# A change to a kernel

A Trainium2 kernel in raw Bass. Each change is traced through the code before it is run; then its result is given, and at the end why.

## The inputs

From the reference program:

~~~python
kernel_name = 'mk_adj_ffn_d1_adj_r2_63d396'
~~~

The reference program's inputs, by name, type and shape:

~~~text
x: float32 [8, 1024, 128]
adj: int32 [8, 1024, 1024]
L0_gnn_W: float32 [256, 128]
L0_gnn_b: float32 [128]
L0_ffn_route_id: int32 [64]
L0_ffn_Wi: float32 [256, 128]
L0_ffn_bi: float32 [256]
L0_ffn_Wr: float32 [2, 16, 256, 256]
L0_ffn_br: float32 [2, 16, 256]
L0_ffn_Ws: float32 [2, 1, 256, 256]
L0_ffn_bs: float32 [2, 1, 256]
L0_ffn_Wo: float32 [128, 256]
L0_ffn_bo: float32 [128]
~~~

## The kernel

This version passes the check below. Parts that the changes do not touch are left out, as marked.

~~~python
from contextlib import ExitStack
import concourse.bass as bass
from concourse import mybir
F32 = mybir.dt.float32
BF16 = mybir.dt.bfloat16
I32 = mybir.dt.int32
ALU = mybir.AluOpType
ACT = mybir.ActivationFunctionType
AX_X = mybir.AxisListType.X
P = 128
TOPK = 25
ROUNDS = 4
EPS = 1e-5
NEG_BIG = -3.0e38
HUBS = 2
CHUNKS = 2
POS = 10
GROUPS = [(0, 1), (1, 1), (2, 2), (4, 2), (6, 2)]
SPLITS = 3
def gnn_ffn_program(nc, x, adj, gnn_W, gnn_b, route_id, Wi, bi, Wr, br, Ws, bs, Wo, bo, out):
    B, N, C = x.shape
    IT = N // P
    T = B * IT
    TT = IT - HUBS
    CW = TT * P // CHUNKS
    HID = Wi.shape[0]
    HC = HID // P
    L, NE = Wr.shape[0], Wr.shape[1]
    E1 = NE + 1
    NB = L * NE + L + 1
    NG = len(GROUPS)
    TABROW = N + 1
    WROW = HC * HID + HC
    NW = L * E1
    ZROWS = 16
    ZEROS = B * N // (P * ZROWS) + 1
    CONSTS = NG + 8
    RANK_AT = {7: [0, 1, 2], 8: [3, 4, 5], 9: [6, 7]}
    assert POS == CHUNKS * NG and HC == 2 and L == 2
    x_t = x.rearrange("b (t p) c -> b p t c", p=P)
    adj_t = adj.rearrange("b (t p) n -> (b t) p n", p=P)
    out_t = out.rearrange("b (t p) c -> b p t c", p=P)
    out_rows = out.rearrange("b (t p) c -> (b t) p c", p=P)
    table = nc.dram_tensor("feature_table", [B * TABROW, C], F32, kind="Internal").ap()
    table_b = table.rearrange("(b r) c -> b r c", b=B)
    folded = nc.dram_tensor("folded_weights", [L * E1, P, WROW], F32, kind="Internal").ap()
    wr_t = Wr.rearrange("l e (j p) d -> (l e) p j d", p=P)
    ws_t = Ws.rearrange("l s (j p) d -> (l s) p j d", p=P)
    with ExitStack() as ctx:
        def sb(name, shape, dt=F32):
            return ctx.enter_context(nc.sbuf_tensor(name, shape, dt))
        def pb(name, shape, dt=F32):
            return ctx.enter_context(nc.psum_tensor(name, shape, dt))
        def sem(name):
            return ctx.enter_context(nc.semaphore(name))
        ident = sb("ident", [P, P])
        identb = sb("identb", [P, P], BF16)
        before = sb("before", [P, P], BF16)
# ... lines 59 to 61 left out
        down = sb("down", [P, N])
# ... lines 63 to 66 left out
        bo_row = sb("bo_row", [1, C])
        wiT = sb("wiT", [P, HID])
        woT = sb("woT", [P, HC, C])
        wsI = sb("wsI", [P, L, HC * HID])
        biasT = sb("biasT", [P, HC, NB])
        bias = sb("bias", [P, E1, L, HC])
        route_f = sb("route_f", [1, 2, T])
# ... lines 74 to 82 left out
        newton = sb("newton", [P, 2, IT])
# ... lines 84 to 86 left out
        adj_sb = sb("adj_sb", [P, 4, N], I32)
        mask = sb("mask", [P, 2, N], BF16)
        at = sb("at", [P, IT, TT * P], BF16)
        rank = sb("rank", [P, 2, IT, TT * P], BF16)
        onehot = sb("onehot", [P, 2, 2, CW], BF16)
        acc = sb("acc", [P, 2, CW])
        aggT = sb("aggT", [P, TT * P])
        most = sb("most", [NG + 1, B * TT])
        most_any = sb("most_any", [NG + 1, 1])
# ... lines 96 to 99 left out
        score = sb("score", [P, HUBS, N])
# ... lines 101 to 109 left out
        x1 = sb("x1", [P, IT, C])
# ... lines 111 to 115 left out
        h0T = xnT
        hT = sb("hT", [P, 2, HC, IT, P])
        wst = sb("wst", [P, IT, WROW])
        y = h0
        w_in = xnf[:, :, :].rearrange("p t c -> p (t c)").rearrange("p (a j d) -> p a j d", a=2, j=HC)
        wi_in = xnT[:, 0:HC, :]
        wo_in = xnT[:, HC:2 * HC, :].rearrange("p a c -> p (a c)")
        bias_in = xnT[0:NB, 2 * HC:3 * HC, :].rearrange("p a c -> p (a c)")
        NIN = 2
        NST = 4
        slot_ps = [pb(f"slot_ps{i}", [P, 512]) for i in range(2)]
        prep_ps = [pb(f"prep_ps{i}", [P, 1024], BF16) for i in range(2)]
        ffn_ps = [pb(f"ffn_ps{i}", [P, 512]) for i in range(4)]
        prep_f = [p[:, :].bitcast(F32) for p in prep_ps]
        s_memset = sem("s_memset")
        s_const = sem("s_const")
# ... lines 132 to 147 left out
        s_adj = [sem(f"s_adj{i}") for i in range(4)]
        s_scored = sem("s_scored")
        s_mask = sem("s_mask")
# ... lines 151 to 156 left out
        s_onehot = sem("s_onehot")
        s_slot = sem("s_slot")
        s_max = sem("s_max")
        s_agg = sem("s_agg")
        s_idx = sem("s_idx")
        s_gath = sem("s_gath")
        s_hubred = sem("s_hubred")
# ... lines 164 to 172 left out
        s_h0c = sem("s_h0c")
        s_in = sem("s_in")
        s_inr = sem("s_inr")
# ... lines 176 to 204 left out
        def rounds(eng, body):
            body(0, 0, True, False, False)
            body(1, 1, True, True, False)
            body(2, 0, True, True, True)
            body(3, 1, True, True, True)
            with eng.Fori(2, B // 2) as q:
                body(q * 2, 0, True, True, True)
                body(q * 2 + 1, 1, True, True, True)
            body(B, 0, False, True, True)
            body(B + 1, 1, False, False, True)
        def again(eng, body):
# ... lines 216 to 221 left out
            with eng.If(some_over > 0):
                with eng.Fori(0, B) as b:
                    with eng.Fori(0, TT) as i:
                        is_over = eng.value_load(over[NG:NG + 1, bass.ds(b * TT + i, 1)], min_val=0, max_val=1)
                        with eng.If(is_over > 0):
                            eng.reg_add(one, one, 1)
                            eng.reg_add(dma, dma, 16)
                            body(b * IT + HUBS + i, b, one, dma)
        def some(t, n=1):
            return slice(t, t + n) if isinstance(t, int) else bass.ds(t, n)
        def weights_of(s, n):
            if not isinstance(s, int) or s > 1:
                return []
            return [m for m in range(2 * (POS * s + n), 2 * (POS * s + n) + 2) if m < NW]
        def matrix(m):
            return (m, NE) if m < L else ((m - L) // NE, (m - L) % NE)
        @block.sync
        def _(sp):
            def load_x(first, many, signal):
                for b in range(first, first + many):
                    sp.dma_start(xs[:, b * IT:(b + 1) * IT, :], x_t[b]).then_inc(s_x[signal], 16)
            load_x(0, 1, 0)
            for a in range(4):
                sp.dma_start(adj_sb[:, a, :], adj_t[(a + HUBS) % IT]).then_inc(s_adj[a], 16)
            sp.dma_start(wi_in, Wi.rearrange("(j p) d -> p j d", p=P)).then_inc(s_small, 16)
            sp.dma_start(wo_in, Wo).then_inc(s_small, 16)
            sp.dma_start(bias_in[0:L * NE], br.rearrange("l e h -> (l e) h")).then_inc(s_small, 16)
            sp.dma_start(bias_in[L * NE:L * NE + L], bs.rearrange("l s h -> (l s) h")).then_inc(s_small, 16)
            sp.dma_start(bias_in[NB - 1:NB], bi.rearrange("(a n) -> a n", a=1)).then_inc(s_small, 16)
            sp.dma_start(gw[:, :, :], gnn_W.rearrange("(j p) d -> p j d", p=P)).then_inc(s_small, 16)
            sp.dma_start(gb[:, :], gnn_b.rearrange("(a n) -> a n", a=1)).then_inc(s_small, 16)
# ... lines 253 to 259 left out
            def round_(s, even, prep, slots, ffn):
                k = s - 2
                for n in range(POS):
                    if ffn and n == 0:
                        for i in range(IT):
                            e = sp.value_load(route[0:1, some(k * IT + i)], min_val=0, max_val=NE)
                            if i == 0 and not (isinstance(s, int) and s == 2):
                                sp.wait_ge(s_r[1], k * IT)
                            sp.dma_start(wst[:, i, :], folded[bass.ds(e, 1)].rearrange("a p w -> (a p) w")
                                         ).then_inc(s_w[i], 16)
                    if prep and n < IT and not (isinstance(s, int) and s == 0 and n < 4):
                        if n >= 4:
                            sp.wait_ge(s_mask, s * TT + n - 3)
                        elif n < 2:
                            sp.wait_ge(s_mask, s * TT + n - 1)
                        else:
                            sp.wait_ge(s_scored, s * HUBS + n - 3)
                        sp.dma_start(adj_sb[:, n % 4, :], adj_t[some(s * IT + (n + HUBS) % IT)].rearrange(
                            "a p n -> (a p) n") if not isinstance(s, int) else adj_t[s * IT + (n + HUBS) % IT]
                                     ).then_inc(s_adj[n % 4], 16)
                    if prep and n == 2:
                        if isinstance(s, int) and s == 0:
                            sp.wait_ge(s_zero, 16 * ZEROS)
                        sp.wait_ge(s_xn, s + 1)
                        sp.dma_start(table_b[some(s), 0:N, :].rearrange("a (t p) c -> (a p) t c", p=P), xn[:, :, :]
                                     ).then_inc(s_tab[even], 16)
                    for m in weights_of(s, n):
                        if m + NIN < NW:
                            sp.wait_ge(s_wT, m + 2)
                            sp.dma_start(w_in[:, m % NIN], ws_t[m + NIN] if m + NIN < L else wr_t[m + NIN - L]
                                         ).then_inc(s_wload[m % NIN], 16)
                    if ffn and n == 6:
                        for i in range(IT):
                            e = sp.value_load(route[0:1, some(k * IT + i)], min_val=0, max_val=NE)
                            sp.wait_ge(s_r[0], k * IT + i + 1)
                            sp.dma_start(wst[:, i, :], folded[bass.ds(e + E1, 1)].rearrange("a p w -> (a p) w")
                                         ).then_inc(s_w[i], 16)
            def all_rounds(s, even, prep, slots, ffn):
                round_(s, even, prep, slots, ffn)
                if isinstance(s, int) and s == 1:
                    sp.wait_ge(s_route, 1)
                    for i in range(NST):
                        sp.wait_ge(s_wstore[i], 16 * len(range(i, NW, NST)))
# ... lines 303 to 305 left out
            def tile_again(t, b, one, dma):
                sp.dma_start(adj_sb[:, 0, :], adj_t[bass.ds(t, 1)].rearrange("a p n -> (a p) n")).then_inc(r_adj, 16)
                e = sp.value_load(route[0:1, bass.ds(t, 1)], min_val=0, max_val=NE)
                for l in range(L):
                    sp.dma_start(wst[:, l, :], folded[bass.ds(e + l * E1, 1)].rearrange("a p w -> (a p) w")
                                 ).then_inc(r_w[l], 16)
                sp.wait_ge(s_const, CONSTS)
                sp.wait_ge(r_y, one)
                sp.dma_start(out_rows[bass.ds(t, 1)].rearrange("a p c -> (a p) c"), y[:, 0, :]).then_inc(r_stored, 16)
                sp.wait_ge(s_const, CONSTS)
                sp.wait_ge(r_stored, dma)
# ... lines 317 to 352 left out
            def first_rest(par):
                pool.reg_add(split_graphs, split_graphs, 1)
                pool.wait_ge(s_const, CONSTS)
                pool.wait_ge(s_hi, split_graphs)
                pool.tensor_tensor(rest[:, :, :], xn[:, :, :], xsplit[:, par, 0],
                                   ALU.subtract).then_inc(s_rest, 1)
            def second_rest(par):
                pool.wait_ge(s_const, CONSTS)
                pool.wait_ge(s_mid, split_graphs)
                pool.tensor_tensor(xsplit[:, par, 2], rest[:, :, :], xsplit[:, par, 1],
                                   ALU.subtract).then_inc(s_split, 1)
# ... lines 364 to 394 left out
            def tile_again(t, b, one, dma):
                pool.wait_ge(s_const, CONSTS)
                pool.wait_ge(r_idx, one)
                for j in range(TOPK):
                    pool.indirect_dma_start(gath[:, j, :], None, table,
                                            bass.IndirectOffsetOnAxis(ap=idx[:, 0, j:j + 1], axis=0)
                                            ).then_inc(r_gath, 16)
            again(pool, tile_again)
        @block.scalar
        def _(act):
            act.wait_ge(s_const, CONSTS)
            def round_(s, even, prep, slots, ffn):
                k = s - 2
                for n in range(POS):
                    for m in weights_of(s, n):
                        l, e = matrix(m)
                        act.wait_ge(s_wfold, m + 1)
                        act.dma_start(folded[l * E1 + e], wst[:, m % NST, :]).then_inc(s_wstore[m % NST], 16)
                    if prep:
                        if n < TT:
                            act.wait_ge(s_adj[n % 4], 32 * s + 16 * (n // 4 + 1))
                            if n >= 2 or not (isinstance(s, int) and s == 0):
                                act.wait_ge(s_tr, s * TT + n - 1)
                            act.activation(mask[:, n % 2, :], adj_sb[:, n % 4, :], ACT.Sign).then_inc(s_mask, 1)
                        if n == 0:
                            act.wait_ge(s_var1, s + 1)
                            act.activation(std[:, :], mv[:, :, 1], ACT.Sqrt).then_inc(s_std1, 1)
                        if n == 2:
                            act.wait_ge(s_xn, s + 1)
                            if ffn:
                                act.wait_ge(s_agg, CHUNKS * (s - 1))
                            act.activation(xsplit[:, even, 0], xn[:, :, :], ACT.Copy).then_inc(s_hi, 1)
                        if n == 4:
                            act.wait_ge(s_rest, s + 1)
                            act.activation(xsplit[:, even, 1], rest[:, :, :], ACT.Copy).then_inc(s_mid, 1)
                    if ffn:
                        if n == 0:
                            for g in range(3):
                                act.wait_ge(s_nT, 3 * k + g + 1)
                                if g < 2:
                                    act.activation(xnT[:, 4 * g:4 * g + 4, :].rearrange("p t c -> p (t c)"),
                                                   ffn_ps[g][:, :], ACT.Copy).then_inc(s_nTc, 1)
                                else:
                                    act.activation(hubT[:, :, :].rearrange("p t c -> p (t c)"),
                                                   ffn_ps[2][:, 0:HUBS * C], ACT.Copy).then_inc(s_nTc, 1)
                        if n == 2:
                            act.wait_ge(s_var2, k + 1)
                            act.activation(std2[:, :], mv2[:, :, 1], ACT.Sqrt).then_inc(s_std2, 1)
                        if n == 3:
                            for g in range(2):
                                act.wait_ge(s_h0T, 2 * k + g + 1)
                                act.activation(h0T[:, 4 * g:4 * g + 4, :].rearrange("p t c -> p (t c)"),
                                               ffn_ps[g][:, :], ACT.Copy).then_inc(s_h0c, 1)
                        if n == 4:
                            for g in range(2):
                                act.wait_ge(s_in, 2 * k + g + 1)
                                for j in range(HC):
                                    ins = act.activation(hT[:, 0, j, 4 * g:4 * g + 4, :].rearrange("p t c -> p (t c)"),
                                                         ffn_ps[2 * (1 - g) + j][:, :], ACT.Relu,
                                                         bias=biasT[:, j, NB - 1:NB])
                                ins.then_inc(s_inr, 1)
                        if n in (5, 7):
                            l = (n - 5) // 2
                            for i in range(IT):
                                act.wait_ge(s_l[l], k * IT + i + 1)
                                for j in range(HC):
                                    c0 = (i // 4) * HID + j * P
                                    ins = act.activation(hT[:, 1 - l, j, i, :], ffn_ps[i % 4][:, c0:c0 + P],
                                                         ACT.Relu, bias=wst[:, i, HC * HID + j:HC * HID + j + 1])
                                ins.then_inc(s_r[l], 1)
                    if prep:
                        if n < TT:
                            act.wait_ge(s_tr, s * TT + n + 1)
                            if n == 0 and not (isinstance(s, int) and s == 0):
                                act.wait_ge(s_rank, 2 * IT * s)
# ... lines 470 to 472 left out
                        for jt in RANK_AT.get(n, []):
                            for c in range(CHUNKS):
                                act.wait_ge(s_rank, 2 * IT * s + 2 * jt + c + 1)
                                if jt == 0 and c == 0 and ffn:
                                    act.wait_ge(s_agg, CHUNKS * (s - 1))
                                act.activation(rank[:, even, jt, c * CW:(c + 1) * CW], prep_f[c][:, 0:CW],
                                               ACT.Copy, bias=-255.0).then_inc(s_q, 1)
                    if ffn and n == POS - 1:
                        for g in range(2):
                            act.wait_ge(s_y, k * 2 + g + 1)
                            act.dma_start(out_t[some(k), :, 4 * g:4 * g + 4, :].rearrange("a p t c -> (a p) t c"),
                                          y[:, 4 * g:4 * g + 4, :]).then_inc(s_out[g], 16)
                    if slots and n == POS - 1:
# ... lines 486 to 489 left out
                        for i in range(IT):
                            t = some((s - 1) * IT + i)
                            ins = act.activation(xnf[:, i, :], xs[:, t, :].rearrange("p a c -> p (a c)"),
                                                 ACT.Identity, bias=shift1[:, t], scale=rstd1[:, t])
                        ins.then_inc(s_xnf, 1)
            rounds(act, round_)
            def tile_again(t, b, one, dma):
# ... lines 497 to 526 left out
        def _(pe):
# ... lines 528 to 530 left out
            def slot(even, first, many, c, bank):
                pe.reg_add(slots_done, slots_done, 1)
                pe.wait_ge(s_onehot, slots_done)
                pe.wait_ge(s_max, slots_done)
                for j in range(many):
                    for p in range(SPLITS):
                        mm = pe.matmul(slot_ps[bank][:, 0:CW], xsplit[:, even, p, first + j, :],
                                       onehot[:, bank, j, :], start=(j == 0 and p == 0),
                                       stop=(j == many - 1 and p == SPLITS - 1))
                mm.then_inc(s_slot, 1)
            def round_(s, even, prep, slots, ffn):
                k = s - 2
                for n in range(POS):
# ... lines 544 to 564 left out
                    if ffn:
# ... lines 566 to 595 left out
                                                  ident[:, :])
                                if i % 4 == 3:
                                    mm.then_inc(s_h0T, 1)
                        if n == 4:
                            for g in range(2):
                                pe.wait_ge(s_h0c, 2 * k + 1 + g)
                                for j in range(HC):
                                    mm = pe.matmul(ffn_ps[2 * (1 - g) + j][:, :], wiT[:, j * P:(j + 1) * P],
                                                   h0T[:, 4 * g:4 * g + 4, :].rearrange("p t c -> p (t c)"),
                                                   start=True, stop=True)
                                mm.then_inc(s_in, 1)
                        if n in (5, 7):
                            l = (n - 5) // 2
                            if l == 0:
                                pe.wait_ge(s_inr, 2 * k + 2)
                            for i in range(IT):
                                pe.wait_ge(s_w[i], (k * L + l + 1) * 16)
                                if l == 1 and i == 0:
                                    pe.wait_ge(s_r[0], (k + 1) * IT)
# ... lines 615 to 620 left out
                                        mm = pe.matmul(ffn_ps[i % 4][:, c1:c1 + P], wst[:, i, c0:c0 + P],
                                                       hT[:, l, kc, i, :], start=(kc == 0), stop=(kc == HC - 1))
                                mm.then_inc(s_l[l], 1)
                        if n == 8:
                            pe.wait_ge(s_r[1], (k + 1) * IT)
                            for i in range(IT):
                                o = ffn_ps[i // 4][:, (i % 4) * P:(i % 4 + 1) * P]
# ... lines 628 to 632 left out
                    if slots:
# ... lines 634 to 639 left out
                        K = pe.value_load(pairs[g:g + 1, 1 - even, c:c + 1], min_val=2, max_val=(TOPK + 1) // 2)
# ... lines 641 to 677 left out
            def tile_again(t, b, one, dma):
# ... lines 679 to 710 left out
                for kc in range(HC):
                    pe.matmul(ffn_ps[3][:, 0:C], hT[:, 0, kc, 0, :], woT[:, kc, :], start=(kc == 0), stop=False)
                pe.matmul(ffn_ps[3][:, 0:C], ones_row[:, :], bo_row[:, :], start=False, stop=True).then_inc(r_o, 1)
            again(pe, tile_again)
        @block.vector
        def _(dve):
            def step(ins):
                dve.drain()
            slots_seen = dve.alloc_register("slots_seen")
            dve.reg_mov(slots_seen, 0)
            dve.wait_ge(s_const, CONSTS)
            dve.memset(acc[:, 0, 0:1], 0.0).then_inc(s_max, 1)
            dve.memset(acc[:, 1, 0:1], 0.0).then_inc(s_max, 1)
            def newton_rstd(out_r, v, sd, tmp):
                r, e = tmp[:, 0, :], tmp[:, 1, :]
                step(dve.reciprocal(r, sd))
                step(dve.tensor_tensor(e, r, r, ALU.mult))
                step(dve.tensor_tensor(e, e, v, ALU.mult))
                step(dve.tensor_scalar(e, e, -0.5, 1.5, ALU.mult, ALU.add))
                step(dve.tensor_tensor(out_r, r, e, ALU.mult))
            def one_hot(par, first, many, c, bank, r):
                dve.tensor_scalar(onehot[:, bank, 0:many, :], rank[:, par, first:first + many, c * CW:(c + 1) * CW],
                                  r, None, ALU.is_equal).then_inc(s_onehot, 1)
            def fold_slot(bank):
                dve.tensor_tensor(acc[:, bank, :], slot_ps[bank][:, 0:CW], acc[:, bank, :],
                                  ALU.max).then_inc(s_max, 1)
            def next_slot():
                dve.reg_add(slots_seen, slots_seen, 1)
                dve.wait_ge(s_slot, slots_seen)
            def round_(s, even, prep, slots, ffn):
                k = s - 2
                for n in range(POS):
                    c, g = n // NG, n % NG
                    par = 1 - even
                    if slots and n == 0:
                        dve.drain()
                        dve.memset(acc[:, :, :], 0.0)
                        dve.wait_ge(s_q, 2 * IT * (s - 1) + 2)
                        for bank in range(2):
                            one_hot(par, *GROUPS[0], 0, bank, ranks[:, bank:bank + 1])
                    if prep:
                        prepare(s, even, n)
                    for m in weights_of(s, n):
                        fold_weights(m)
                    if slots:
                        first, many = GROUPS[g]
                        if n == 0:
                            dve.wait_ge(s_const, CONSTS)
                            dve.wait_ge(s_pairs, s)
                        K = dve.value_load(pairs[g:g + 1, par, c:c + 1], min_val=2, max_val=(TOPK + 1) // 2)
                        with dve.Fori(1, K) as j:
                            for bank in range(2):
                                next_slot()
                                one_hot(par, first, many, c, bank, ranks[:, bass.ds(j * 2 + bank, 1)])
                                fold_slot(bank)
                        if n + 1 < NG:
                            dve.wait_ge(s_q, 2 * IT * (s - 1) + 2 * sum(GROUPS[g + 1]))
                        for bank in range(2):
                            next_slot()
                            if n + 1 < POS:
                                one_hot(par, *GROUPS[(n + 1) % NG], (n + 1) // NG, bank, ranks[:, bank:bank + 1])
                            fold_slot(bank)
                        if g == NG - 1:
                            dve.drain()
                            if ffn and c == 0:
                                dve.wait_ge(s_gnn, 2 * (s - 1))
                            dve.tensor_tensor(aggT[:, c * CW:(c + 1) * CW], acc[:, 0, :], acc[:, 1, :],
                                              ALU.max).then_inc(s_agg, 1)
                            if c < CHUNKS - 1:
                                dve.drain()
                                dve.memset(acc[:, :, :], 0.0)
                        if n in (4, 8):
                            reduce_hub(s, (n - 4) // 4, ffn)
                    if ffn:
                        finish(s, k, n)
            def prepare(s, even, n):
# ... lines 787 to 800 left out
                if n == 1:
# ... lines 802 to 813 left out
                    for i in range(IT):
                        t = some(s * IT + i)
                        ins = dve.tensor_scalar(xn[:, i, :], xs[:, t, :].rearrange("p a c -> p (a c)"), mean1[:, t],
                                                rstd1[:, t], ALU.subtract, ALU.mult)
                    ins.then_inc(s_xn, 1)
                if n == 7:
                    dve.wait_ge(s_cnt, s + 1)
# ... lines 821 to 827 left out
                    step(dve.tensor_scalar(mostc[:, 1, :], mostc[:, 0, :], 0.5, 0.25, ALU.mult, ALU.add))
                    dve.tensor_scalar(pairs[:, even, :], mostc[:, 1, :], 2.0, float((TOPK + 1) // 2), ALU.max,
                                      ALU.min).then_inc(s_pairs, 1)
                if n >= TT:
                    r = n - TT
                    for h in range(HUBS):
                        if r == 0:
                            a = TT + h
                            dve.wait_ge(s_adj[a % 4], 32 * s + 32)
                            dve.scalar_tensor_tensor(out=score[:, h, :], in0=adj_sb[:, a % 4, :], scalar=0.0,
                                                     in1=down[:, :], op0=ALU.not_equal,
                                                     op1=ALU.mult).then_inc(s_scored, 1)
                    dve.drain()
                    for h in range(HUBS):
                        dve.max(top[:, h, 8 * r:8 * r + 8], score[:, h, :])
# ... lines 843 to 846 left out
                    else:
                        dve.tensor_scalar(floor[:, :], top[:, :, TOPK], 0.0, NEG_BIG, ALU.is_gt, ALU.mult)
                        dve.tensor_scalar(idx[:, :, :], top[:, :, 0:TOPK], -1.0, base[:, some(s)],
                                          ALU.mult, ALU.add).then_inc(s_idx, HUBS)
            def reduce_hub(s, h, ffn):
                b = s - 1
                dve.wait_ge(s_gath, (b * HUBS + h + 1) * (16 * TOPK))
                dve.tensor_reduce(hub_max[:, :], gath[:, :, :].rearrange("p k c -> p c k"), AX_X,
                                  ALU.max).then_inc(s_hubred, 1)
                dve.drain()
                if ffn and h == 0:
                    dve.wait_ge(s_nT, 3 * (s - 1))
                dve.tensor_scalar(hub[:, h, :], hub_max[:, :], floor[:, h:h + 1], None, ALU.max).then_inc(s_hub, 1)
            def fold_weights(m):
                l, e = matrix(m)
                if m == 0:
                    dve.wait_ge(s_wT, 1)
                    dve.tensor_copy(wiT[:, :], ffn_ps[2][:, 0:HID])
                    dve.tensor_copy(woT[:, :, :].rearrange("p j n -> p (j n)"), ffn_ps[2][:, HID:HID + HC * C])
                    step(dve.tensor_copy(biasT[:, :, :].rearrange("p j n -> p (j n)"), ffn_ps[3][:, 0:HC * NB]))
                    for ll in range(L):
                        for j in range(HC):
                            shared = biasT[:, j, L * NE + ll:L * NE + ll + 1]
                            dve.tensor_scalar(bias[:, 0:NE, ll, j], biasT[:, j, ll * NE:(ll + 1) * NE], shared, None,
                                              ALU.add)
                            dve.tensor_copy(bias[:, NE, ll, j:j + 1], shared)
                    dve.drain()
                    dve.wait_ge(s_small, 9 * 16)
                    rf, ok = route_f[:, 0, :], route_f[:, 1, :]
                    step(dve.tensor_copy(rf, route_in[:, :]))
                    step(dve.tensor_scalar(ok, rf, 0.0, None, ALU.is_ge))
                    step(dve.scalar_tensor_tensor(out=ok, in0=rf, scalar=float(NE), in1=ok, op0=ALU.is_lt,
                                                  op1=ALU.mult))
                    step(dve.scalar_tensor_tensor(out=rf, in0=rf, scalar=float(NE), in1=ok, op0=ALU.subtract,
                                                  op1=ALU.mult))
                    dve.tensor_scalar(route[:, :], rf, float(NE), None, ALU.add).then_inc(s_route, 1)
                dve.wait_ge(s_wT, m + 2)
                if m >= NST:
                    dve.wait_ge(s_wstore[m % NST], 16 * (m // NST))
                o = wst[:, m % NST, 0:HC * HID]
                dve.tensor_copy(wst[:, m % NST, HC * HID:WROW], bias[:, e, l, :])
                if m < L:
                    step(dve.tensor_copy(wsI[:, l, :], ffn_ps[m % 2][:, :]))
                    for j in range(HC):
                        c0 = j * HID + j * P
                        dve.tensor_tensor(wsI[:, l, c0:c0 + P], wsI[:, l, c0:c0 + P], ident[:, :], ALU.add)
                    dve.drain()
                    dve.tensor_copy(o, wsI[:, l, :]).then_inc(s_wfold, 1)
                else:
                    dve.tensor_tensor(o, ffn_ps[m % 2][:, :], wsI[:, l, :], ALU.add).then_inc(s_wfold, 1)
            def finish(s, k, n):
                if n == 1:
                    for g in range(2):
                        dve.wait_ge(s_gnn, 2 * k + g + 1)
                        t = some(k * IT + 4 * g, 4)
                        dve.scalar_tensor_tensor(out=x1[:, 4 * g:4 * g + 4, :].rearrange("p t c -> p (t c)"),
                                                 in0=ffn_ps[g][:, :], scalar=0.0,
                                                 in1=xs[:, t, :].rearrange("p t c -> p (t c)"), op0=ALU.max,
                                                 op1=ALU.add)
                    dve.drain()
                    for i in range(IT):
                        dve.bn_stats(st2[:, i, :], x1[:, i, :])
                    dve.drain()
                    for i in range(IT):
                        dve.bn_aggr(mv2[:, i, :], st2[:, i, :])
                    dve.drain()
                    dve.tensor_scalar(mv2[:, :, 1], mv2[:, :, 1], EPS, None, ALU.add).then_inc(s_var2, 1)
                if n == 2:
                    dve.wait_ge(s_std2, k + 1)
                    newton_rstd(r2[:, :], mv2[:, :, 1], std2[:, :], newton)
                    if not (isinstance(s, int) and s == 2):
                        for g in range(2):
                            dve.wait_ge(s_out[g], 16 * k)
                    for i in range(IT):
                        ins = dve.tensor_scalar(h0[:, i, :], x1[:, i, :], mv2[:, i, 0:1], r2[:, i:i + 1],
                                                ALU.subtract, ALU.mult)
                    ins.then_inc(s_h0, 1)
                if n == 8:
                    for g in range(2):
                        dve.wait_ge(s_o, 2 * k + g + 1)
                        dve.tensor_tensor(y[:, 4 * g:4 * g + 4, :].rearrange("p t c -> p (t c)"), ffn_ps[g][:, :],
                                          x1[:, 4 * g:4 * g + 4, :].rearrange("p t c -> p (t c)"),
                                          ALU.add).then_inc(s_y, 1)
# ... lines 930 to 970 left out
_INS = ['x', 'adj', 'L0_gnn_W', 'L0_gnn_b', 'L0_ffn_route_id', 'L0_ffn_Wi', 'L0_ffn_bi', 'L0_ffn_Wr', 'L0_ffn_br',
        'L0_ffn_Ws', 'L0_ffn_bs', 'L0_ffn_Wo', 'L0_ffn_bo']
_OUTS = [((8, 1024, 128), 'float32')]
def kernel(**inputs):
# ... lines 975 to 980 left out
    for name in _INS:
        a = _np.ascontiguousarray(inputs[name])
        arrays[f"in_{name}_dram"] = a
        args.append(nc.dram_tensor(f"in_{name}_dram", a.shape, _mybir.dt.from_np(a.dtype), kind="ExternalInput").ap())
    for i, (shape, dtype) in enumerate(_OUTS):
        dt = _mybir.dt.from_np(_np.dtype(dtype))
        args.append(nc.dram_tensor(f"out_{i}_dram", shape, dt, kind="ExternalOutput").ap())
# ... lines 988 to 992 left out
~~~

## The check

Each version is built for the chip and then run in the instruction-level simulator with its race detector on. The run must end, and the outputs must be finite and agree with the reference within bounds. A version can fail by a data race, a semaphore race, a deadlock, NaN or inf, wrong values, a read of memory that it has not written, or a refusal by the build. The simulator fills memory that was never written with NaN and refuses most reads of bytes that still belong to an earlier tile. The race detector takes semaphore waits and drains, with what follows from them, as order. Queue order serves between TensorE's matmuls and transposes, except in the row-tile case below; on another engine it does not order a compute instruction's write after an earlier compute instruction's read, whatever the distance. It also counts as data races, when nothing orders them, two engines on one PSUM bank and 32-partition quadrant, reads included; two matmuls from different row tiles of one tiling mode into one bank and quadrant; and two Pool instructions in which different Q7 cores both read or both write the same 16 partitions, the cores being counted from each operand's start partition. A wait on an engine's compute instruction covers its earlier compute instructions. Most reads of SBUF or PSUM bytes last written under another tensor's name are refused, padding included.

## Change 1, to the kernel above

~~~diff
--- before.py
+++ after.py
@@ -35,6 +35,10 @@
     ZROWS = 16
     ZEROS = B * N // (P * ZROWS) + 1
     CONSTS = NG + 8
+    ORDER = [2, 3, 4, 5, 0, 1, 6, 7]
+    TOP_AT = (5, 6, 7, 9)
+    REDUCE_AT = (3, 7)
+    IN_AT, LAYER_AT, OUT_AT = (4, 5), [{6: range(0, IT)}, {7: range(0, IT // 2), 8: range(IT // 2, IT)}], 9
     RANK_AT = {7: [0, 1, 2], 8: [3, 4, 5], 9: [6, 7]}
     assert POS == CHUNKS * NG and HC == 2 and L == 2
     x_t = x.rearrange("b (t p) c -> b p t c", p=P)
@@ -242,7 +246,7 @@
                     sp.dma_start(xs[:, b * IT:(b + 1) * IT, :], x_t[b]).then_inc(s_x[signal], 16)
             load_x(0, 1, 0)
             for a in range(4):
-                sp.dma_start(adj_sb[:, a, :], adj_t[(a + HUBS) % IT]).then_inc(s_adj[a], 16)
+                sp.dma_start(adj_sb[:, a, :], adj_t[ORDER[a]]).then_inc(s_adj[a], 16)
             sp.dma_start(wi_in, Wi.rearrange("(j p) d -> p j d", p=P)).then_inc(s_small, 16)
             sp.dma_start(wo_in, Wo).then_inc(s_small, 16)
             sp.dma_start(bias_in[0:L * NE], br.rearrange("l e h -> (l e) h")).then_inc(s_small, 16)
@@ -260,6 +264,17 @@
             def round_(s, even, prep, slots, ffn):
                 k = s - 2
                 for n in range(POS):
+                    for q in (range(4) if n == 0 else [n + 3] if n < 5 else []):
+                        if not prep or (isinstance(s, int) and s == 0 and q < 4):
+                            continue
+                        if q >= 2:
+                            sp.wait_ge(s_mask, s * TT + q - 3)
+                        else:
+                            sp.wait_ge(s_scored, s * HUBS + q - 1)
+                        tile = ORDER[q]
+                        sp.dma_start(adj_sb[:, q % 4, :], adj_t[s * IT + tile] if isinstance(s, int) else
+                                     adj_t[some(s * IT + tile)].rearrange("a p n -> (a p) n")
+                                     ).then_inc(s_adj[q % 4], 16)
                     if ffn and n == 0:
                         for i in range(IT):
                             e = sp.value_load(route[0:1, some(k * IT + i)], min_val=0, max_val=NE)
@@ -267,16 +282,6 @@
                                 sp.wait_ge(s_r[1], k * IT)
                             sp.dma_start(wst[:, i, :], folded[bass.ds(e, 1)].rearrange("a p w -> (a p) w")
                                          ).then_inc(s_w[i], 16)
-                    if prep and n < IT and not (isinstance(s, int) and s == 0 and n < 4):
-                        if n >= 4:
-                            sp.wait_ge(s_mask, s * TT + n - 3)
-                        elif n < 2:
-                            sp.wait_ge(s_mask, s * TT + n - 1)
-                        else:
-                            sp.wait_ge(s_scored, s * HUBS + n - 3)
-                        sp.dma_start(adj_sb[:, n % 4, :], adj_t[some(s * IT + (n + HUBS) % IT)].rearrange(
-                            "a p n -> (a p) n") if not isinstance(s, int) else adj_t[s * IT + (n + HUBS) % IT]
-                                     ).then_inc(s_adj[n % 4], 16)
                     if prep and n == 2:
                         if isinstance(s, int) and s == 0:
                             sp.wait_ge(s_zero, 16 * ZEROS)
@@ -412,10 +417,11 @@
                         act.dma_start(folded[l * E1 + e], wst[:, m % NST, :]).then_inc(s_wstore[m % NST], 16)
                     if prep:
                         if n < TT:
-                            act.wait_ge(s_adj[n % 4], 32 * s + 16 * (n // 4 + 1))
+                            q = ORDER.index(n + HUBS)
+                            act.wait_ge(s_adj[q % 4], 32 * s + 16 * (q // 4 + 1))
                             if n >= 2 or not (isinstance(s, int) and s == 0):
                                 act.wait_ge(s_tr, s * TT + n - 1)
-                            act.activation(mask[:, n % 2, :], adj_sb[:, n % 4, :], ACT.Sign).then_inc(s_mask, 1)
+                            act.activation(mask[:, n % 2, :], adj_sb[:, q % 4, :], ACT.Sign).then_inc(s_mask, 1)
                         if n == 0:
                             act.wait_ge(s_var1, s + 1)
                             act.activation(std[:, :], mv[:, :, 1], ACT.Sqrt).then_inc(s_std1, 1)
@@ -445,17 +451,16 @@
                                 act.wait_ge(s_h0T, 2 * k + g + 1)
                                 act.activation(h0T[:, 4 * g:4 * g + 4, :].rearrange("p t c -> p (t c)"),
                                                ffn_ps[g][:, :], ACT.Copy).then_inc(s_h0c, 1)
-                        if n == 4:
-                            for g in range(2):
-                                act.wait_ge(s_in, 2 * k + g + 1)
-                                for j in range(HC):
-                                    ins = act.activation(hT[:, 0, j, 4 * g:4 * g + 4, :].rearrange("p t c -> p (t c)"),
-                                                         ffn_ps[2 * (1 - g) + j][:, :], ACT.Relu,
-                                                         bias=biasT[:, j, NB - 1:NB])
-                                ins.then_inc(s_inr, 1)
-                        if n in (5, 7):
-                            l = (n - 5) // 2
-                            for i in range(IT):
+                        if n in IN_AT:
+                            g = IN_AT.index(n)
+                            act.wait_ge(s_in, 2 * k + g + 1)
+                            for j in range(HC):
+                                ins = act.activation(hT[:, 0, j, 4 * g:4 * g + 4, :].rearrange("p t c -> p (t c)"),
+                                                     ffn_ps[2 * (1 - g) + j][:, :], ACT.Relu,
+                                                     bias=biasT[:, j, NB - 1:NB])
+                            ins.then_inc(s_inr, 1)
+                        for l in range(L):
+                            for i in LAYER_AT[l].get(n, []):
                                 act.wait_ge(s_l[l], k * IT + i + 1)
                                 for j in range(HC):
                                     c0 = (i // 4) * HID + j * P
@@ -477,7 +482,7 @@
                                     act.wait_ge(s_agg, CHUNKS * (s - 1))
                                 act.activation(rank[:, even, jt, c * CW:(c + 1) * CW], prep_f[c][:, 0:CW],
                                                ACT.Copy, bias=-255.0).then_inc(s_q, 1)
-                    if ffn and n == POS - 1:
+                    if ffn and n == OUT_AT:
                         for g in range(2):
                             act.wait_ge(s_y, k * 2 + g + 1)
                             act.dma_start(out_t[some(k), :, 4 * g:4 * g + 4, :].rearrange("a p t c -> (a p) t c"),
@@ -596,19 +601,18 @@
                                                   ident[:, :])
                                 if i % 4 == 3:
                                     mm.then_inc(s_h0T, 1)
-                        if n == 4:
-                            for g in range(2):
-                                pe.wait_ge(s_h0c, 2 * k + 1 + g)
-                                for j in range(HC):
-                                    mm = pe.matmul(ffn_ps[2 * (1 - g) + j][:, :], wiT[:, j * P:(j + 1) * P],
-                                                   h0T[:, 4 * g:4 * g + 4, :].rearrange("p t c -> p (t c)"),
-                                                   start=True, stop=True)
-                                mm.then_inc(s_in, 1)
-                        if n in (5, 7):
-                            l = (n - 5) // 2
-                            if l == 0:
+                        if n in IN_AT:
+                            g = IN_AT.index(n)
+                            pe.wait_ge(s_h0c, 2 * k + 2)
+                            for j in range(HC):
+                                mm = pe.matmul(ffn_ps[2 * (1 - g) + j][:, :], wiT[:, j * P:(j + 1) * P],
+                                               h0T[:, 4 * g:4 * g + 4, :].rearrange("p t c -> p (t c)"),
+                                               start=True, stop=True)
+                            mm.then_inc(s_in, 1)
+                        for l in range(L):
+                            if l == 0 and n in LAYER_AT[0]:
                                 pe.wait_ge(s_inr, 2 * k + 2)
-                            for i in range(IT):
+                            for i in LAYER_AT[l].get(n, []):
                                 pe.wait_ge(s_w[i], (k * L + l + 1) * 16)
                                 if l == 1 and i == 0:
                                     pe.wait_ge(s_r[0], (k + 1) * IT)
@@ -621,7 +625,7 @@
                                         mm = pe.matmul(ffn_ps[i % 4][:, c1:c1 + P], wst[:, i, c0:c0 + P],
                                                        hT[:, l, kc, i, :], start=(kc == 0), stop=(kc == HC - 1))
                                 mm.then_inc(s_l[l], 1)
-                        if n == 8:
+                        if n == OUT_AT:
                             pe.wait_ge(s_r[1], (k + 1) * IT)
                             for i in range(IT):
                                 o = ffn_ps[i // 4][:, (i % 4) * P:(i % 4 + 1) * P]
@@ -779,8 +783,8 @@
                             if c < CHUNKS - 1:
                                 dve.drain()
                                 dve.memset(acc[:, :, :], 0.0)
-                        if n in (4, 8):
-                            reduce_hub(s, (n - 4) // 4, ffn)
+                        if n in REDUCE_AT:
+                            reduce_hub(s, REDUCE_AT.index(n), ffn)
                     if ffn:
                         finish(s, k, n)
             def prepare(s, even, n):
@@ -828,15 +832,15 @@
                     step(dve.tensor_scalar(mostc[:, 1, :], mostc[:, 0, :], 0.5, 0.25, ALU.mult, ALU.add))
                     dve.tensor_scalar(pairs[:, even, :], mostc[:, 1, :], 2.0, float((TOPK + 1) // 2), ALU.max,
                                       ALU.min).then_inc(s_pairs, 1)
-                if n >= TT:
-                    r = n - TT
+                if n == 4:
                     for h in range(HUBS):
-                        if r == 0:
-                            a = TT + h
-                            dve.wait_ge(s_adj[a % 4], 32 * s + 32)
-                            dve.scalar_tensor_tensor(out=score[:, h, :], in0=adj_sb[:, a % 4, :], scalar=0.0,
-                                                     in1=down[:, :], op0=ALU.not_equal,
-                                                     op1=ALU.mult).then_inc(s_scored, 1)
+                        q = ORDER.index(h)
+                        dve.wait_ge(s_adj[q % 4], 32 * s + 16 * (q // 4 + 1))
+                        dve.scalar_tensor_tensor(out=score[:, h, :], in0=adj_sb[:, q % 4, :], scalar=0.0,
+                                                 in1=down[:, :], op0=ALU.not_equal,
+                                                 op1=ALU.mult).then_inc(s_scored, 1)
+                if n in TOP_AT:
+                    r = TOP_AT.index(n)
                     dve.drain()
                     for h in range(HUBS):
                         dve.max(top[:, h, 8 * r:8 * r + 8], score[:, h, :])
@@ -921,7 +925,7 @@
                         ins = dve.tensor_scalar(h0[:, i, :], x1[:, i, :], mv2[:, i, 0:1], r2[:, i:i + 1],
                                                 ALU.subtract, ALU.mult)
                     ins.then_inc(s_h0, 1)
-                if n == 8:
+                if n == OUT_AT:
                     for g in range(2):
                         dve.wait_ge(s_o, 2 * k + g + 1)
                         dve.tensor_tensor(y[:, 4 * g:4 * g + 4, :].rearrange("p t c -> p (t c)"), ffn_ps[g][:, :],
~~~

### Trace

1. Diff by hunk.
- Constants: adds `ORDER`, `TOP_AT`, `REDUCE_AT`, `IN_AT`, `LAYER_AT`, `OUT_AT`.
- SP prologue: loads `adj_t[ORDER[a]]` into `adj_sb` slots 0..3, on `s_adj`.
- SP `round_`: adjacency loads q=0..3 at n=0 and q=n+3 at n=1..4, gated by `s_mask` or `s_scored`. The old block goes.
- ACT mask: slot `q % 4` replaces `n % 4`.
- ACT FFN: input layer over n=4,5; layer 0 at n=6; layer 1 at n=7,8; `ffn_ps`, `hT`, `s_inr`, `s_r`.
- ACT output DMA: `OUT_AT`, still 9.
- PE: the same placement on `ffn_ps`; output matmuls go to n=9.
- DVE `reduce_hub`: n=3,7 instead of 4,8. It contains a `dve.drain()`.
- DVE scoring at n=4; top rounds at n=5,6,7,9 instead of 6..9, each with a drain.
- DVE `finish`: y moves from n=8 to n=9.

2. Are adjacency slots reused too early? Round s, q=0 waits `s_scored` >= 2s-1. Slot 0 last held q=4 (tile 0) of round s-1, whose score is increment 2(s-1)+1 = 2s-1. q=1 waits 2s, the second score. q=2 waits `s_mask` >= 6s-1; slot 2 held q=6, tile 6, masked at n=4, count 6(s-1)+5. q=3 waits 6s. q=4..7 wait 6s+1..6s+4, the masks of n=0..3. All match.

3. Do the readers find the right tile? ACT n=0..3 gives q=0..3 and waits 32s+16; n=4,5 gives q=6,7 on slots 2,3 and waits 32s+32. DVE scores h=0,1 with q=4,5 on slots 0,1 at 32s+32. A slot's second load is gated by its first reader, so no two loads share one semaphore in flight. For s=0, q<4 is skipped because the prologue loaded those slots.

4. Can SP block the ring? DVE at n=4 needs q=5, which SP issues at the head of n=2. That needs `s_mask` 6s+2 (ACT n=1) and, at s=0, the n=1 wait `s_wT` 5, for which DVE folds of n=0,1 suffice. ACT n=4 needs q=6 from SP n=3, gated by ACT n=2. No cycle shows.

5. Input layer banks. g=0 writes `ffn_ps[2]`, `[3]` and g=1 at n=5 writes `[0]`, `[1]`, both after `s_h0c` >= 2k+2, when ACT has read banks 0 and 1. Layer 0 waits `s_inr` 2k+2. Layer 1 keeps its `s_r[0]` wait at i=0, n=7. The lines between, which hold any bank wait for i>=4, are left out; the split does not change the i order. Output matmuls wait `s_r[1]` (k+1)*IT, reached at ACT n=8.

6. ACT at n=8 now has layer work before its rank copies. The PE placement of ranks is left out, but the passing version had this same order (layer, then ranks) at n=7, and the four tiles need only PE's FFN part of n=8. Nothing printed makes a cycle.

7. y now follows all the slots and the last drain of n=9. Does the next x1 write race with y's read of x1, especially in round B+1, where `slots` is false and no n=0 drain runs? ACT executes `act.wait_ge(s_y, k * 2 + g + 1)` at n=9 before `s_xnf` and before the next round's `s_nTc`. PE's GNN results read the xnT that ACT copied, and DVE waits `s_gnn` before writing x1. That chain orders x1 and also the reuse of banks 0 and 1. The h0 rewrite at n=2 waits `s_out`.

8. Hub reduction at n=3: `s_gath` for graph s-1 depends on `s_idx` from n=9 of round s-1. hub[0] waits `s_nT` 3(s-1), produced at PE n=0. `floor` and `idx` are rewritten at n=9, after both reductions. The Pool order in `graph` is left out; an earlier `s_hubred` can only release it sooner.

9. Score and top. The score written at n=4 is read after the n=5 drain. The earlier round's `max` reads are separated by the n=0 drain.

10. Drains have moved, so what stood behind each old one? At n=4, g=4=NG-1, c=0, DVE runs `dve.drain()`, the aggT `tensor_tensor`, `dve.drain()`, then `dve.memset(acc[:, :, :], 0.0)`. In the old code `reduce_hub` followed at once, and its `dve.drain()` completed the memset. In the new code n=4 is not in `REDUCE_AT`, so nothing follows the memset within the slot block. `finish` has no n=4 arm.

11. What orders that memset before the first `fold_slot` of n=5, which reads acc? With `prep` true, `prepare(s, even, 5)` runs and 5 is in `TOP_AT`, so its `dve.drain()` does. That covers rounds 1..B-1; round 0 has no slots.

12. Round B=8 is `body(B, 0, False, True, True)`: prep False, slots True. `prepare` is not called. `weights_of` returns nothing for s=8. From the memset, DVE goes to n=5: `K = dve.value_load(...)`, then `Fori(1, K)`, which has at least one trip because K>=2. That trip does `next_slot()`, `one_hot(...)` and `fold_slot(0)`, with `acc[:, bank, :]` as input and output. There is no drain on this path.

13. Does `next_slot` cover it? It waits `s_slot` for the j=0 slot of n=5, bank 0. That PE slot waits `s_onehot` for a `one_hot` issued in the tail of n=4, before the memset, and `s_max` for the fold two slots earlier (two initial increments), also before it. Neither reaches the memset. The new j=1 `one_hot` is later than the memset, but this fold does not wait on its slot. Bank 1's first fold is alike.

14. Could another engine carry it? The memset increments nothing, and no later DVE increment is awaited by that slot: ACT's `s_agg` waits are met by aggT, which precedes the memset. At n=0 the case differs, because the two `one_hot` calls come after the memset and their slots cover it. The Trainium skill's VectorE page says the DVE pipeline flush does not make a same-engine read after write safe without a semaphore; a `value_load` is no drain in the printed code.

15. Weighing: adjacency, FFN and y movements close on their waits. The unclosed access is acc at n=4 to n=5 in round B, on every run, since K>=2 and the branch is static. The numbers would probably still be right, as `one_hot` stands between, but the detector counts only waits and drains. The forecast is a data race between `memset(acc)` and `fold_slot`.

Verdict before the run: it fails with a data race (chance of passing: 10 in 100).

### Result

The version failed with a data race.

~~~text
RaceCondition: Single-core race (core 0)
READ(acc) without proper synchronization with prior op WRITE(acc) which is DVE instruction #1675, but this READ is only synchronized with DVE instructions through #1674.
Prior Instruction I-12669 : DVE Memset out=[dt.float32@acc_set:[[768, 128], [1, 768]]] mode=Const constant=0 
Current Instruction I-12693 : DVE TensorTensor out=[dt.float32@acc_set:[[768, 128], [1, 384]]] in=[dt.float32@slot_ps0_set:[[512, 128], [1, 384]], dt.float32@acc_set:[[768, 128], [1, 384]]] op=AluOpType.max  update:S[s_max]++1
~~~

## Trying a fix

Steps 10 to 13 found this fault. The message's Prior is the n=4 `memset(acc)`, DVE #1675; its Current is a `fold_slot(0)` on `slot_ps0`, synchronized only through #1674. The repair must complete that memset in rounds without `prepare`, so the drain belongs directly behind it.

~~~diff
--- before.py
+++ after.py
@@ -783,5 +783,5 @@
                             if c < CHUNKS - 1:
                                 dve.drain()
-                                dve.memset(acc[:, :, :], 0.0)
+                                step(dve.memset(acc[:, :, :], 0.0))
                         if n in REDUCE_AT:
                             reduce_hub(s, REDUCE_AT.index(n), ffn)
~~~

`step` drains DVE after the memset, so both banks' first folds of n=5 follow it in every round. The drain waits on no other engine and changes no semaphore count, so it brings no deadlock. The n=0 memset keeps its cover through the `one_hot` calls behind it. The remaining risk is a second fault in the rest of round B, in round B+1 or in the left-out retry path, where other moved drains may matter; the printed waits appear to close those. Chance of passing: 88 in 100.

The patched version passed the check.

The run confirms that a drain behind the n=4 memset closes the reported pair, and the check found nothing behind it; the patched version was not run on a chip. It cures the fault and keeps all of change 1. In rounds 1 to B-1, where the n=5 drain already served, the added one is redundant; a drain only where `prep` is false was not tried. The message names no n, but the only line changed is the n=4 `memset(acc)`, so the pass bears out that this was the reported write.

## Why change 1 failed

The deciding rule is the stated check: only waits and drains, with what follows from them, order a DVE read after a DVE write. Before the change, the `dve.drain()` inside `reduce_hub` at n=4 protected these lines in every round with slots. The Trainium skill's VectorE page denies that the pipeline flush makes this safe, yet measured one intervening DVE op removing stale reads; `one_hot` intervenes here. A wrong result on a chip is therefore unlikely; not run.

The trace in hindsight. The forecast was right. Steps 10 to 13 decided it and hold. Recounted: B = 8, K at least 2, and two initial `s_max` increments, so a slot waits for the fold two slots back.

The message settles the buffer and the pair, memset against fold through `slot_ps0`; it does not name the round, which follows by elimination over the printed rounds. Step 4's claim that DVE folds suffice for `s_wT` 5, step 5's bank reuse, step 6's rank placement, step 7's chain through PE and step 8's Pool order rest on left-out lines. The patched version keeps change 1's placement and passed, so the simulator found no fault there.

To carry over. When a helper containing a drain is moved to another phase, list the reads and writes before its old place and find what orders each one before the later accesses that conflict with it, in every round variant, including the tail rounds where `prep` is false.
